# A change to a kernel

A Trainium2 kernel in raw Bass. Each change is traced through the code before it is run; then its result is given, and at the end why.

## The inputs

From the reference program:

~~~python
kernel_name = 'mk_gps_d1_gnn_r8_5b1157'
~~~

The reference program's inputs, by name, type and shape:

~~~text
x: float32 [1250, 768]
src: int32 [40000]
dst: int32 [40000]
edge_type_3: int32 [40000]
L0_gnn_W1: float32 [3, 768, 768]
L0_gnn_q1: float32 [768, 4]
L0_gnn_k1: float32 [768, 4]
L0_gnn_b1: float32 [768]
L0_gnn_W2: float32 [3, 768, 768]
L0_gnn_q2: float32 [768, 1]
L0_gnn_k2: float32 [768, 1]
L0_gnn_b2: float32 [768]
L0_mix_W_qkv: float32 [768, 2304]
L0_mix_b_qkv: float32 [2304]
L0_mix_W_out: float32 [768, 768]
L0_mix_b_out: float32 [768]
L0_ffn_weight_t: int8 [768, 768]
L0_ffn_bias: float32 [768]
~~~

## The kernel

This version passes the check below. Parts that the changes do not touch are left out, as marked.

~~~python
from contextlib import ExitStack
import concourse.bass as bass
from concourse import mybir
F32 = mybir.dt.float32
F16 = mybir.dt.float16
BF16 = mybir.dt.bfloat16
I32 = mybir.dt.int32
I8 = mybir.dt.int8
U16 = mybir.dt.uint16
ALU = mybir.AluOpType
ACT = mybir.ActivationFunctionType
AX = mybir.AxisListType
ds = bass.ds
P = 128
N = 1250
D = 768
E = 40000
# ... lines 18 to 20 left out
K6 = D // P
NB = -(-N // P)
# ... lines 23 to 27 left out
ND = NW * WD
# ... lines 29 to 31 left out
ET = 125
NT = E // ET
NP = NT // 2
# ... lines 35 to 45 left out
WN = 21
NWN = ND // WN
KN = WN * R
QN = NB * KN
QH = QN // 2
NTAB = 64
# ... lines 52 to 58 stand in the diff
A_STEP = 4096
MAGIC = 12582912.0
def build(nc, x, src, dst, et, W1, q1, k1, b1, W2, q2, k2, b2, Wqkv, bqkv, Wo, bo, wf, bf, W1t, W2t, out):
    ctx = ExitStack()
    with ctx:
        def sem(name):
            return ctx.enter_context(nc.semaphore(name))
        base = 16512
        used = [base]
        def keep(name, shape, dt, size):
            n = size
            for s in shape[1:]:
                n *= s
            t = nc.alloc_sbuf_tensor_at(name, shape, dt, offset=used[0])
            used[0] += -(-n // 32) * 32
            return t
        def place(name, shape, dt, offset):
            return nc.alloc_sbuf_tensor_at(name, shape, dt, offset=base + KEEP + -(-offset // 32) * 32)
# ... lines 77 to 79 left out
        pat = keep("pat", [P, QN], U16, 2)
        iota_l = keep("iota_l", [P, P], F16, 2)
        neg_w = keep("neg_w", [P, NWN], F32, 4)
        kcol = keep("kcol", [P, NB, R * H], F32, 4)
        kcol_leak = keep("kcol_leak", [P, NB, R * H], F32, 4)
        mkt = keep("mkt", [P, H, NW], F32, 4)
        stat = keep("stat", [P, 2, 2, 6], F32, 4)
        mv = keep("mv", [P, 2, 2], F32, 4)
        rstd = keep("rstd", [P, 2, 1], F32, 4)
        bq_col = keep("bq_col", [P, K6], F32, 4)
        cst = keep("cst", [P, 4], F32, 4)
        vare = keep("vare", [P, 2, 1], F32, 4)
        fmv = keep("fmv", [P, NDB, 2], F32, 4)
# ... lines 93 to 99 stand in the diff
        wqk2_hi = keep("wqk2_hi", [P, K6, 2 * R], F16, 2)
        wqk2_lo = keep("wqk2_lo", [P, K6, 2 * R], F16, 2)
        codeT = keep("codeT", [P, NT], F32, 4)
        sloT = keep("sloT", [P, NT], F32, 4)
        assert used[0] <= base + KEEP, used
        xt_hi = place("xt_hi", [P, K6, NPAD], F16, 0)
        xt_lo = place("xt_lo", [P, K6, NPAD], F16, 15360)
# ... lines 107 to 130 left out
        bsum = place("bsum", [P, D], F32, 182272)
        b2_bc0 = place("b2_bc0", [P, D], F32, 173056)
# ... lines 133 to 138 stand in the diff
        hn = [place(f"hn{j}", [P, NDB, CW], F32, 72288 + 15360 * j) for j in range(2)]
        kq2 = place("kq2", [2 * R, NPAD], F32, 82944)
        CT = place("CT", [P, NWN, NB, R, WN], U16, 127008)
        assert 127008 + NWN * QN * 2 <= 202900
# ... lines 143 to 148 left out
        e_flt = place("e_flt", [P, 3, 3, ET], F32, 102816)
        e_key = place("e_key", [P, 3, ET], F32, 107328)
        tmm = place("tmm", [P, 3, 2], F32, 108832)
        tbc = place("tbc", [P, 3, 2, NTAB], F32, 108864)
        srow = place("srow", [NTAB, 2, NT], F32, 110400)
        wlo = place("wlo", [NTAB, 2], F32, 112960)
        tix = place("tix", [NTAB, 2, NT], F32, 112992)
# ... lines 156 to 162 stand in the diff
        e_lo = place("e_lo", [P, 3, ET], F32, 121440)
# ... lines 164 to 211 left out
        def scratch(name, shape, dt):
            return nc.dram_tensor(name, shape, dt, kind="Internal").ap()
        acc_d = scratch("acc_d", (NPAD, D), F32)
        xr_d = scratch("xr_d", (H, R, NB, P, HD), F32)
        x2_d = scratch("x2_d", (R, NB, P, 2 * D), F16)
        kq_d = scratch("kq_d", (2 * R * H, NPAD), F32)
# ... lines 218 to 224 stand in the diff
        y_d = scratch("y_d", (ND, D), F32)
        def sub(t, i):
            v = t[:, ds(i, 1)]
# ... lines 228 to 231 left out
        consts_done = sem("consts_done")
# ... lines 233 to 245 left out
        g_done = sem("g_done")
# ... lines 247 to 282 left out
        e_row = sem("e_row")
        e_base = sem("e_base")
        tab_st = sem("tab_st")
        tab_in = sem("tab_in")
        kbc_in = sem("kbc_in")
# ... lines 288 to 293 stand in the diff
        ct_out = [sem(f"ct_out{j}") for j in range(2)]
# ... lines 295 to 350 left out
        def weights_free(eng, c):
            if c < C_Q:
                eng.wait_ge(g_done, NB * (c + 1))
            elif c < C_O:
                eng.wait_ge(q_done, 3 * NRG * (c - C_Q + 1))
            else:
                eng.wait_ge(g_done, NB * (c - 1))
        CH = chunks()
        def w1_segments():
            out, p = [], 0
            while p < NW // 2:
# ... lines 362 to 365 left out
                    q += 1
# ... lines 367 to 380 stand in the diff
        def load_windows(sp, w0, w1, which):
# ... lines 382 to 401 left out
        def store_h(sp, h, parts=(0, 1)):
# ... lines 403 to 430 left out
        def _(sp):
            for a, arr in enumerate((src, dst, et)):
                rows = arr.rearrange("(t e) -> t e", e=ET)
                sp.dma_start(e_int[:, 0:2, a, :], rows[0:2 * P, :].rearrange("(c p) e -> p c e", p=P)).then_inc(e_in, 16)
                sp.dma_start(e_int[0:NT - 2 * P, 2, a, :], rows[2 * P:NT, :]).then_inc(e_in, 16)
            sp.wait_ge(consts_done, 1)
# ... lines 437 to 446 left out
                sp.dma_start(wst[c % 2][:, :, :], CH[c]).then_inc(w_in[c % 2], 16)
# ... lines 448 to 454 stand in the diff
            chunk_load(3)
            for c in range(2):
                if c == 1:
                    chunk_load(4)
                with sp.Fori(0, NB // 2) as ii:
                    store_window(sp, W_K + c * (NB // 2) + ii, cb, 0)
            for c in range(2):
                chunk_load(5 + c)
                with sp.Fori(0, NB // 2) as ii:
# ... lines 464 to 469 stand in the diff
            sp.dma_start(qkn2[:, :, 0:1], q2.rearrange("(k p) h -> p k h", p=P), allow_slow_non_contiguous=True).then_inc(qkn_in, 16)
# ... lines 471 to 475 left out
                sp.dma_start(wt[t % 3][:, :], w[t // K6 % R, t % K6 * P:(t % K6 + 1) * P, :]).then_inc(wt_in[t % 3], 16)
# ... lines 477 to 494 stand in the diff
            sp.dma_start(kq_d[:, :], kq[:, :]).then_inc(kq_st, 16)
            for m in range(2):
# ... lines 497 to 504 stand in the diff
                with sp.Fori(0, NB // 2) as ii:
                    for j in range(2):
                        i = 2 * ii + j
                        sp.wait_ge(g_free, 4 * NB + c * NB + i + 3)
                        sp.dma_start(acc_d[ds(i * P, P), c * CW:(c + 1) * CW], sub(X, i)[:, c * CW:(c + 1) * CW]).then_inc(acc_out, 16)
# ... lines 510 to 519 left out
            for p0, p1, chunk in w1_segments():
                with sp.Fori(p0, p1) as wi:
                    for jw in range(2):
                        w = 2 * wi + jw
                        sp.wait_ge(mb_done, w + 3)
                        sp.dma_start(mb_d[ds(w, 1), :, :].rearrange("o p n -> (o p) n"), mb[jw][0:WK, :]).then_inc(mb_out[jw], 16)
# ... lines 526 to 638 left out
        def _(pool):
            pool.memset(X[:, NB - 1, :], 0.0).then_inc(consts_done, 1)
# ... lines 641 to 646 left out
            pool.memset(V[:, :, :, P:P + 1].rearrange("p b k o -> p (b k) o"), 1.0).then_inc(consts_done, 1)
            pool.wait_ge(consts_done, 2)
            pool.affine_select(out=ident[:, :], in_=ident[:, :], compare_op=ALU.not_equal, fill=1.0, base=0,
                               pattern=[[-1, P]], channel_multiplier=1).then_inc(consts_done, 1)
            pool.wait_ge(consts_done, 3)
            pool.tensor_copy(ident16[:, :], ident[:, :]).then_inc(consts_done, 1)
# ... lines 653 to 655 left out
            pool.affine_select(out=ltri[:, :], in_=ones[0:NTAB, 0:NTAB], compare_op=ALU.is_gt, fill=0.0, base=0,
                               pattern=[[1, NTAB]], channel_multiplier=-1).then_inc(e_const, 1)
# ... lines 658 to 661 left out
            pool.tensor_copy(identb[:, :], ident[:, :]).then_inc(consts_done, 1)
            def w_lo_part(c):
                pool.wait_ge(w_hi_done, c + 1)
                if c >= 2:
                    weights_free(pool, c - 2)
                pool.tensor_tensor(w_lo[c % 2][:, :, :], wst[c % 2][:, :, :], w_hi[c % 2][:, :, :], ALU.subtract).then_inc(w_lo_done, 1)
            def rstd_part(j, n, mean_var, out, rows=P):
                pool.wait_ge(mv_done, n + 1)
                pool.tensor_tensor(vare[0:rows, j, :], mean_var[0:rows, 1:2], cst[0:rows, 0:1], ALU.add).then_inc(vare_done, 1)
                pool.wait_ge(vare_done, n + 1)
                pool.tensor_tensor(out[0:rows, :], vare[0:rows, j, :], cst[0:rows, 1:2], ALU.pow).then_inc(rstd_done, 1)
            with pool.Fori(0, NB // 2) as ii:
                for j in range(2):
# ... lines 675 to 689 stand in the diff
            for n in range(K6 * NRG):
                g, p6 = n // K6, n % K6
                pool.wait_ge(y_hi, n + 1)
                pool.tensor_tensor(yt_lo[:, p6, g * RG:(g + 1) * RG], yv[n % 2][:, :], yt_hi[:, p6, g * RG:(g + 1) * RG],
                                   ALU.subtract).then_inc(y_lo, 1)
            w_lo_part(C_X)
            w_lo_part(C_X + 1)
            for m in range(2, 2 * R):
                w_lo_part(C_X + m)
            pool.wait_ge(g_done, 12 * NB)
# ... lines 700 to 713 left out
            pool.wait_ge(g_done, 18 * NB)
            for r in range(1, R):
                pool.memset(x2[r][:, :, 2 * D:2 * D + 1], 1.0).then_inc(one_done, 1)
            for g in range(NG):
                for r in range(R):
                    with pool.Fori(0, NB // 2) as ss:
                        for j in range(2):
# ... lines 721 to 723 left out
                            pool.tensor_tensor(pl2[j][:, 0:GW], p2[j][:, :], ph2[j][:, 0:GW], ALU.subtract).then_inc(plo_done, 1)
# ... lines 725 to 730 left out
            for b in range(NDB):
                pool.wait_ge(f_step, 3 * b + 1)
                pool.tensor_tensor(fx[0:DB, b, :], fx[0:DB, b, :], bf_bc[0:DB, :], ALU.add).then_inc(fb_done, 1)
        @block.scalar
        def _(act):
# ... lines 736 to 742 left out
            with act.Fori(0, NB // 2) as ii:
                for j in range(2):
                    for hf in range(2):
                        n = 2 * (2 * ii + j) + hf
                        act.wait_ge(tr_done, n + 1)
                        act.activation(xt_hi[:, 3 * hf:3 * hf + 3, ds((2 * ii + j) * P, P)],
                                       ps[:, 2 * j + hf, 0:3 * P].rearrange("p (k n) -> p k n", k=3), ACT.Copy).then_inc(th_done, 1)
            act.sem_inc(ct_ev, 1)
            act.sem_inc(ct_out[0], 16)
            act.sem_inc(ct_out[1], 16)
            def window_out(w, bank, stage, u, stored):
# ... lines 754 to 759 stand in the diff
                        n = c * NB + 2 * ii + j
                        act.wait_ge(g_free, n + 3)
                        act.wait_ge(kv_out, n + 1)
                        act.activation(ev_m[j][:, :], ev_t[j][:, :], ACT.Relu, scale=-1.0).then_inc(kv_m, 1)
                        act.wait_ge(kv_m, n + 1)
                        act.activation(ev_m[j][:, :], ev_m[j][:, :], ACT.Exp, scale=-1.0).then_inc(kv_e, 1)
# ... lines 766 to 781 stand in the diff
                        act.wait_ge(q_out, n + 1)
# ... lines 783 to 799 stand in the diff
                if n >= 2:
                    act.wait_ge(y_v, n - 1)
# ... lines 802 to 807 stand in the diff
            act.activation(wqk2_hi[:, :, :], ps[:, 5, 0:K6 * 2 * R].rearrange("p (k n) -> p k n", k=K6), ACT.Copy).then_inc(wqk_step, 1)
# ... lines 809 to 812 left out
            act.activation(kcol_leak[:, :, :], kcol[:, :, :], ACT.Copy, scale=0.2).then_inc(kl_done, 1)
            act.sem_inc(ev_out[0], 16)
            act.sem_inc(ev_out[1], 16)
            act.sem_inc(mb_out[0], 16)
            act.sem_inc(mb_out[1], 16)
            act.sem_inc(mb_done, 2)
            act.sem_inc(mt_tr, 2)
# ... lines 820 to 824 left out
            def xr_part(n, k, j):
                act.wait_ge(ev_out[j], 16 * k + 16)
                act.wait_ge(g_done, 6 * NB + n + 1)
                act.activation(ev[j][:, :], ps[:, 6 + j, 0:CW], ACT.Copy).then_inc(g_free, 1)
            def mask(w, jw):
                act.wait_ge(mt_tr, w + 1)
                act.activation(mt[jw][:, :, :].rearrange("p a (u k) -> p u a k", u=2),
                               CT[:, ds(2 * w, 2), :, :, :].rearrange("p u a r d -> p u a (r d)"),
                               ACT.Relu, bias=cst[:, 3:4], scale=BIG).then_inc(mt_done, 1)
# ... lines 834 to 966 left out
        def _(dve):
# ... lines 968 to 986 left out
            dve.wait_ge(consts_done, 2)
# ... lines 988 to 1008 left out
            dve.wait_ge(consts_done, 5)
            dve.tensor_copy(pat[:, :], patf[:, :]).then_inc(pat_done, 1)
# ... lines 1011 to 1014 left out
            dve.tensor_copy(srow[:, 1, :], ps[0:NTAB, 7, 0:NT]).then_inc(e_row, 1)
            dve.wait_ge(e_const, 1)
            dve.wait_ge(e_row, 1)
            dve.tensor_scalar(wrk[:, :], srow[:, 0, :], wlo[:, 1:2], None, ALU.is_le).then_inc(e_row, 1)
            dve.wait_ge(e_row, 2)
            dve.scalar_tensor_tensor(ovl[:, :], srow[:, 1, :], wlo[:, 0:1], wrk[:, :], ALU.is_ge, ALU.mult).then_inc(e_row, 1)
            dve.wait_ge(e_row, 3)
            dve.scalar_tensor_tensor(srow[:, 0, :], ovl[:, :], -1000.0, tix[:, 1, :], ALU.mult, ALU.add)
            dve.tensor_tensor(srow[:, 1, :], ovl[:, :], tix[:, 0, :], ALU.mult).then_inc(e_row, 1)
            dve.wait_ge(e_row, 4)
            dve.tensor_reduce(tab[:, 3:4], srow[:, 0, :], AX.X, ALU.min)
            dve.tensor_reduce(tab[:, 4:5], srow[:, 1, :], AX.X, ALU.max).then_inc(e_row, 1)
            dve.wait_ge(e_row, 5)
            dve.tensor_scalar(tab[:, 0:1], tab[:, 3:4], float(NP - 3), None, ALU.min).then_inc(e_base, 1)
            dve.wait_ge(e_base, 1)
            dve.tensor_tensor(tab[:, 5:6], tab[:, 4:5], tab[:, 0:1], ALU.subtract).then_inc(e_base, 1)
            dve.wait_ge(e_base, 2)
            dve.tensor_scalar(tab[:, 1:2], tab[:, 5:6], 3.0, None, ALU.max).then_inc(e_row, 1)
            dve.wait_ge(e_tr, 2)
# ... lines 1034 to 1040 stand in the diff
                    dve.bn_stats(stat[0:rows, j, hf, :], src[0:rows, hf * CW:(hf + 1) * CW]).then_inc(st_done, 1)
                dve.wait_ge(st_done, 2 * n + 2)
                dve.memset(tick[:, j:j + 1], 0.0)
                dve.bn_aggr(mean_var[0:rows, :], stat[0:rows, j, :, :].rearrange("p a b -> p (a b)")).then_inc(mv_done, 1)
            def lo_half(i, j, hf):
                dve.wait_ge(th_done, 2 * i + hf + 1)
                dve.tensor_tensor(xt_lo[:, 3 * hf:3 * hf + 3, ds(i * P, P)],
                                  ps[:, 2 * j + hf, 0:3 * P].rearrange("p (k n) -> p k n", k=3),
                                  xt_hi[:, 3 * hf:3 * hf + 3, ds(i * P, P)], ALU.subtract).then_inc(tl_done, 1)
            with dve.Fori(0, NB // 2) as ii:
                for j in range(2):
                    row_stats(sub(X, 2 * ii + j), j, 2 * ii + j, mv[:, j, :])
                for j in range(2):
# ... lines 1054 to 1056 left out
                    dve.tensor_scalar(xn[j][:, :], sub(X, i), mv[:, j, 0:1], rstd[:, j, :], ALU.subtract, ALU.mult).then_inc(ln_done, 1)
# ... lines 1058 to 1060 left out
            dve.sem_inc(oh_free, OHS // 2 - 1)
            def one_hots(w, tile0, count, first):
                with dve.Fori(0, count) as jj:
                    slot = (first + jj) % (OHS // 2) * 2
# ... lines 1065 to 1074 stand in the diff
            dve.wait_ge(bias_in, 64)
            dve.wait_ge(tab_in, 16)
            dve.wait_ge(pat_done, 1)
            count_part(0)
            for c in range(2):
                with dve.Fori(0, NB // 2) as ii:
                    for j in range(2):
                        n = c * NB + 2 * ii + j
                        dve.wait_ge(g_done, n + 1)
                        dve.wait_ge(kv_out, n + 1)
                        dve.tensor_tensor(ev_t[j][:, :], ps[:, 6 + j, 0:CW], bk_bc[:, c * CW:(c + 1) * CW], ALU.add).then_inc(g_free, 1)
                        if j == 0:
                            count_part(W_K + c * (NB // 2) + ii + 1)
                    for j in range(2):
                        n = c * NB + 2 * ii + j
                        dve.wait_ge(kv_e, n + 1)
                        dve.scalar_tensor_tensor(sub(KF, 2 * ii + j)[:, c * CW:(c + 1) * CW], ev_t[j][:, :], 0.0, ev_m[j][:, :],
                                                 ALU.max, ALU.add).then_inc(kv_out, 1)
            for c in range(2):
                with dve.Fori(0, NB // 2) as ii:
                    for j in range(2):
                        i = 2 * ii + j
                        n = (2 + c) * NB + i
                        dve.wait_ge(g_done, n + 1)
# ... lines 1099 to 1104 stand in the diff
            dve.tensor_copy(spread[:, :, :].rearrange("p k (u n) -> p (k u) n", u=2),
                            ident[0:2 * K6, 0:2 * K6].unsqueeze(2).to_broadcast([2 * K6, 2 * K6, P // 2])).then_inc(kvd_done, 1)
            dve.wait_ge(kvd_done, 1)
            for p6 in range(K6):
                o = p6 % 3 * (P + 1)
                for hf in range(2):
                    h0, h1 = 64 * hf, 64 * hf + 64
# ... lines 1112 to 1123 stand in the diff
                        dve.wait_ge(q_out, n + 1)
                        dve.tensor_scalar(q_t[g % 2][:, :], ps[:, g, 0:RG], sub(bq_col, 3 * c + fb), None, ALU.add).then_inc(q_free, 1)
                        if g % 2:
                            for g2 in (g - 1, g):
                                n2 = (3 * c + fb) * NRG + g2
# ... lines 1129 to 1135 stand in the diff
            def invert(g):
                dve.wait_ge(r_step, g + 1)
                dve.reciprocal(rden[:, g * RG:(g + 1) * RG], rden[:, g * RG:(g + 1) * RG]).then_inc(r_step, 1)
            for g in range(NRG):
# ... lines 1140 to 1143 left out
                if g == 0:
                    count_part(W_A)
                for p6 in range(K6):
                    n = K6 * g + p6
# ... lines 1148 to 1155 stand in the diff
            dve.tensor_tensor(wqk2_lo[:, :, :], ps[:, 5, 0:K6 * 2 * R].rearrange("p (k n) -> p k n", k=K6), wqk2_hi[:, :, :],
                              ALU.subtract).then_inc(wqk_step, 1)
            dve.wait_ge(kc_done, 1)
            dve.tensor_copy(kcol[:, :, :], ps[:, 4, 0:NB * 2 * R * H].rearrange("p (i n) -> p i n", i=NB)[:, :, R * H:2 * R * H]).then_inc(kc_free, 1)
            for c in range(2):
                with dve.Fori(0, NB // 2) as ii:
                    for j in range(2):
                        i = 2 * ii + j
                        dve.wait_ge(g_done, 4 * NB + c * NB + i + 1)
                        dve.tensor_tensor(sub(X, i)[:, c * CW:(c + 1) * CW], ps[:, 6 + j, 0:CW], sub(X, i)[:, c * CW:(c + 1) * CW],
                                          ALU.add).then_inc(g_free, 1)
            dve.sem_inc(mk_step, 10)
            dve.wait_ge(kbc_in, 96)
            def maxima(w, jw):
                dve.wait_ge(mb_done, w + 3)
                dve.wait_ge(mk_step, 5 * w + 10)
                for h in range(H):
# ... lines 1173 to 1176 left out
                    dve.tensor_tensor_reduce(out=tt_junk[h % 2][0:WK, :], in0=kbc[0:WK, h, :], in1=mb[jw][0:WK, :], scale=1.0, scalar=2 * BIG,
                                             op0=ALU.subtract, op1=ALU.max, accum_out=mk4[jw][0:WK, h:h + 1]).then_inc(mk_step, 1)
            def keep_maxima(w, jw):
                dve.wait_ge(mk_step, 5 * w + 14)
                dve.tensor_copy(mkt[0:WK, :, ds(w, 1)].rearrange("p h o -> p (h o)"), mk4[jw][0:WK, :]).then_inc(mk_step, 1)
# ... lines 1182 to 1185 left out
            def softmax_tables(t0, nh, tr_count, q_sem, q_count, mr, qr, al, al2, mx, mx2, tq):
# ... lines 1187 to 1191 left out
                for r in range(R):
                    dve.tensor_tensor(al[0:NW, r, :, :].rearrange("p h (u d) -> p h u d", u=2),
                                      mr[0:NW, :, :].rearrange("p h (u r d) -> p h u r d", u=2, r=R)[:, :, :, r, :],
                                      qv[:, r, :, :].rearrange("p h (u d) -> p h u d", u=2), ALU.add).then_inc(t_step, 1)
                dve.wait_ge(t_step, t0 + 4)
                flat = al[0:NW, :, :, :].rearrange("p a b c -> p (a b c)")
                dve.scalar_tensor_tensor(al2[0:NW, :, :, :].rearrange("p a b c -> p (a b c)"), flat, 0.2, flat, ALU.mult, ALU.max).then_inc(t_step, 1)
# ... lines 1199 to 1203 left out
                dve.scalar_tensor_tensor(mx[0:NW, :, :], mx2[0:NW, :, :], 1e-2 * BIG, mx2[0:NW, :, :], ALU.is_gt, ALU.mult).then_inc(t_step, 1)
                dve.wait_ge(t_step, t0 + 8)
                tv = tq[0:NW, :, :, :].rearrange("p s (r h) d -> p s r h d", r=R)
                for r in range(R):
                    dve.tensor_tensor(tv[:, 0, r, :, :], qv[:, r, :, :], mx[0:NW, :, :], ALU.subtract).then_inc(t_step, 1)
# ... lines 1209 to 1287 left out
            def group_out(g):
                dve.wait_ge(mm_done, H * R * NB + (g + 1) * R * NB + 2)
                for b in range(2):
                    k = 8 * g + 4 * b
                    bank = 4 * (g % 2) + 2 * b
# ... lines 1293 to 1353 left out
            def block_out(b):
                dve.wait_ge(fb_done, b + 1)
                dve.wait_ge(f_mm, b + 1)
                for hf in range(2):
                    cols = slice(hf * CW, (hf + 1) * CW)
                    dve.scalar_tensor_tensor(fx[0:DB, b, cols], ps[0:DB, 4 + 2 * (b % 2) + hf, 0:CW], 0.02 * 0.01, fx[0:DB, b, cols],
                                             ALU.mult, ALU.add).then_inc(f_out, 1)
# ... lines 1361 to 1365 left out
        def _(pe):
            pe.wait_ge(consts_done, 4)
# ... lines 1368 to 1376 left out
            pe.wait_ge(e_row, 6)
            pe.wait_ge(e_const, 1)
            pe.matmul(ps[0:NTAB, 4, 0:1], ltri[:, :], tab[:, 1:2], start=True, stop=True).then_inc(e_tr, 1)
# ... lines 1380 to 1388 left out
            def product(c, t_hi, t_lo, i, bank):
                hi, lo = w_hi[c % 2], w_lo[c % 2]
                for k in range(K6):
                    a_hi, a_lo = t_hi[:, k, ds(i * P, P)], t_lo[:, k, ds(i * P, P)]
                    pe.matmul(ps[:, bank, 0:CW], a_hi, hi[:, k, :], start=(k == 0), stop=False)
                    pe.matmul(ps[:, bank, 0:CW], a_hi, lo[:, k, :], start=False, stop=False)
# ... lines 1395 to 1403 stand in the diff
                            mm = pe.matmul(ps[:, bank + q, 0:QH], oh_p[0:ET, ds(slot, 1), :].rearrange("p o n -> p (o n)"),
                                             oh_q[0:ET, ds(slot, 1), q * QH:(q + 1) * QH].rearrange("p o n -> p (o n)"),
                                             start=start and u == 0, stop=stop and u == 1, skip_group_check=True)
# ... lines 1407 to 1413 stand in the diff
                tile(count - 1, False, True).then_inc(ct_cnt, 1)
            pe.wait_ge(tab_in, 16)
            for c in range(4):
                pe.wait_ge(w_lo_done, c + 1)
                with pe.Fori(0, NB // 2) as ii:
                    for j in range(2):
                        n = c * NB + 2 * ii + j
# ... lines 1421 to 1431 stand in the diff
                o = p6 % 3 * (P + 1)
                for b in range(NB):
                    rows = P if b < NB - 1 else TAIL
                    last = pe.matmul(ps[:, 4 + p6 // 3, o:o + P + 1], KF[0:rows, b, p6 * P:(p6 + 1) * P], V[0:rows, b, p6, :],
# ... lines 1436 to 1441 stand in the diff
                for k in range(K6):
# ... lines 1443 to 1451 left out
            pe.wait_ge(ct_ev, W_Q + 1)
            for c in range(2):
# ... lines 1454 to 1464 stand in the diff
                                n = (3 * c + fb) * NRG + g
# ... lines 1466 to 1471 left out
                    if c == 0 and fb == 0:
                        pe.wait_ge(kvd_done, 2)
# ... lines 1474 to 1484 stand in the diff
                    last = pe.matmul(ps[0:2 * K6, g, 0:RG], zm[:, p6, :], QF[:, p6, g * RG:(g + 1) * RG], start=(p6 == 0), stop=(p6 == K6 - 1))
# ... lines 1486 to 1488 left out
            for n in range(K6 * NRG):
                g, p6 = n // K6, n % K6
                if p6 == 0:
# ... lines 1492 to 1494 left out
                pe.matmul(ps[:, n % 2, 0:RG], kvd[:, p6, :], QF[:, p6, g * RG:(g + 1) * RG], start=True, stop=True)
# ... lines 1496 to 1504 stand in the diff
                    for k in range(K6):
# ... lines 1506 to 1522 left out
            pe.wait_ge(ct_ev, NWN + 1)
            for c in range(2):
                cc = C_O + c
                pe.wait_ge(w_lo_done, cc + 1)
                with pe.Fori(0, NB // 2) as ii:
                    for j in range(2):
                        pe.wait_ge(g_free, 4 * NB + c * NB + 2 * ii + j + 1)
                        product(cc, yt_hi, yt_lo, 2 * ii + j, 6 + j).then_inc(g_done, 1)
# ... lines 1531 to 1541 left out
            for p0, p1, chunk in w1_segments():
# ... lines 1543 to 1545 left out
                with pe.Fori(p0, p1) as wi:
                    for jw in range(2):
                        w = 2 * wi + jw
                        after = p1 < NW // 2 or jw == 0
                        if chunk[jw] is not None:
                            for j in range(2):
                                pe.wait_ge(g_free, 6 * NB + 2 * w + j + 1)
                                product(C_X + chunk[jw], xt_hi, xt_lo, 2 * w + j - NB * chunk[jw], 6 + j).then_inc(g_done, 1)
# ... lines 1554 to 1613 left out
            def unit_products2(g, r, s, j, first):
# ... lines 1615 to 1617 left out
                for b in range(2):
                    bank = 4 * (g % 2) + 2 * b
# ... lines 1620 to 1691 left out
~~~

## The check

Each version is built for the chip and then run in the instruction-level simulator with its race detector on. The run must end, and the outputs must be finite and agree with the reference within bounds. A version can fail by a data race, a semaphore race, a deadlock, NaN or inf, wrong values, a read of memory that it has not written, or a refusal by the build. The simulator fills memory that was never written with NaN and refuses most reads of bytes that still belong to an earlier tile.

## Change 1, to the kernel above

~~~diff
--- before.py
+++ after.py
@@ -52,7 +52,7 @@
 GN = GW // WN
 NG = ND // GW
 M2_0 = 1
-KEEP = 9856
+KEEP = 9088
 WT_TILES = 2 * R * K6
 PW = 25
 OHS = 8
@@ -93,7 +93,7 @@
         frstd = keep("frstd", [P, NDB, 1], F32, 4)
         tick = keep("tick", [P, 2], F32, 4)
         ones = keep("ones", [P, P], F32, 4)
-        tabrow = keep("tabrow", [1, 4 * NTAB], I32, 4)
+        tabrow = keep("tabrow", [1, NTAB], I32, 4)
         zm = keep("zm", [P, K6, 2 * K6], F32, 4)
         wqk_hi = keep("wqk_hi", [P, K6, 2 * R * H], F16, 2)
         wqk_lo = keep("wqk_lo", [P, K6, 2 * R * H], F16, 2)
@@ -133,6 +133,8 @@
         oh_q = place("oh_q", [P, OHS, QN], F16, 190720)
         oh_p = place("oh_p", [P, OHS, P], F16, 200800)
         cb = [place(f"cb{j}", [P, QN], U16, 185344 + 1280 * j) for j in range(2)]
+        gap_b = place("gap_b", [P, 2, 2 * P], F16, 187904)
+        gap_c = place("gap_c", [P, 2, 2 * P], F16, 157952)
         cc_ = [place(f"cc{j}", [P, QN], U16, 145408 + 1280 * j) for j in range(2)]
         ev = [place(f"ev{j}", [P, CW], F32, 67584 + 1536 * j) for j in range(2)]
         ev2 = [place(f"ev2_{j}", [P, 2, CW], F16, 67584 + 1536 * j) for j in range(2)]
@@ -156,7 +158,7 @@
         ovl = place("ovl", [NTAB, NT], F32, 115552)
         wrk = place("wrk", [NTAB, NT], F32, 116832)
         tab = place("tab", [NTAB, 8], F32, 118112)
-        tabi = place("tabi", [NTAB, 4], I32, 118144)
+        tabi = place("tabi", [NTAB, 1], I32, 118144)
         ltri = place("ltri", [NTAB, NTAB], F32, 118176)
         e_blk = place("e_blk", [P, 3, ET], F32, 118432)
         e_code = place("e_code", [P, 3, ET], F32, 119936)
@@ -218,7 +220,7 @@
         kq2_d = scratch("kq2_d", (2 * R, NPAD), F32)
         mb_d = scratch("mb_d", (NW, WK, ND), BF16)
         ct_d = scratch("ct_d", (P, NWN, QN), U16)
-        tab_d = scratch("tab_d", (1, 4 * NTAB), I32)
+        tab_d = scratch("tab_d", (1, NTAB), I32)
         tq_d = scratch("tq_d", (2, R * H, ND), F32)
         tq2_d = scratch("tq2_d", (2, R, ND), F32)
         h_d = scratch("h_d", (ND, D), F32)
@@ -288,6 +290,8 @@
         blk_done = sem("blk_done")
         pat_done = sem("pat_done")
         oh_rdy = sem("oh_rdy")
+        lo_abs = sem("lo_abs")
+        lo_rdy = sem("lo_rdy")
         oh_free = sem("oh_free")
         ct_cnt = sem("ct_cnt")
         ct_ev = sem("ct_ev")
@@ -367,14 +371,15 @@
                 out.append((p, q, (chunk(2 * p), chunk(2 * p + 1))))
                 p = q
             return out
-        def window(eng, w, with_tile0=True):
-            tile0 = eng.value_load(tabrow[0:1, ds(4 * w, 1)], min_val=0, max_val=NP - 3) if with_tile0 else None
-            count = eng.value_load(tabrow[0:1, ds(4 * w + 1, 1)], min_val=3, max_val=NP)
-            first = eng.value_load(tabrow[0:1, ds(4 * w + 2, 1)], min_val=0, max_val=NWN * NP)
+        def window(eng, w):
+            word = eng.value_load(tabrow[0:1, ds(w, 1)], min_val=0, max_val=(NWN * NP << 16) + (NP << 8) + NP)
+            tile0 = eng.snap(word & 255, min_val=0, max_val=NP - 3)
+            count = eng.snap((word >> 8) & 255, min_val=3, max_val=NP)
+            first = eng.snap(word >> 16, min_val=0, max_val=NWN * NP)
             return tile0, count, first
-        W_K, W_V, W_Q, W_A = 0, 2 * (NB // 2), 6 * (NB // 2), 6 * (NB // 2) + 2 * K6 + 1
-        def att_window(n):
-            return W_A + n - n // 4 if n % 4 != 3 and W_A + n - n // 4 < NWN else None
+        W_K, W_V, W_S, W_Q, W_R, W_A = 0, NB, 3 * NB, 3 * NB + 2, 3 * NB + 2 + 3 * K6, 3 * NB + 3 + 3 * K6
+        ATT_STEPS = (0, 3, 5, 8, 11, 13, 16, 19, 21)
+        assert W_A + len(ATT_STEPS) == NWN
         def store_window(sp, w, stage, u):
             sp.wait_ge(ct_ev, w + 2)
             sp.dma_start(ct_d[:, ds(w, 1), :].rearrange("p o n -> p (o n)"), stage[u][:, :]).then_inc(ct_out[u], 16)
@@ -448,7 +453,7 @@
             chunk_load(0)
             chunk_load(1)
             sp.wait_ge(e_row, 7)
-            sp.dma_start(tab_d.rearrange("o (w c) -> (o w) c", c=4), tabi[:, :]).then_inc(tab_st, 16)
+            sp.dma_start(tab_d.rearrange("o w -> w o"), tabi[:, :]).then_inc(tab_st, 16)
             sp.wait_ge(tab_st, 16)
             sp.dma_start(tabrow[:, :], tab_d[:, :]).then_inc(tab_in, 16)
             chunk_load(2)
@@ -464,6 +469,8 @@
                     for u in range(2):
                         store_window(sp, W_V + 2 * (c * (NB // 2) + ii) + u, cb, u)
             chunk_load(7)
+            for u in range(2):
+                store_window(sp, W_S + u, cb, u)
             sp.wait_ge(kvs_done, 2)
             sp.dma_start(qkn[:, :, 0, :], q1.rearrange("(k p) h -> p k h", p=P), allow_slow_non_contiguous=True).then_inc(qkn_in, 16)
             sp.dma_start(qkn[:, :, 1, :], k1.rearrange("(k p) h -> p k h", p=P), allow_slow_non_contiguous=True).then_inc(qkn_in, 16)
@@ -477,18 +484,19 @@
             for t in range(3):
                 wq_load(t)
             for q in range(K6):
-                store_window(sp, W_Q + 2 * q, cc_, 0)
+                store_window(sp, W_Q + 3 * q, cc_, 0)
+                store_window(sp, W_Q + 3 * q + 1, cc_, 1)
                 for t in range(3 * q + 3, 3 * q + 6):
                     wq_load(t)
-                store_window(sp, W_Q + 2 * q + 1, cc_, 1)
+                store_window(sp, W_Q + 3 * q + 2, cc_, 0)
             for t in range(WT_TILES // 2 + 3, WT_TILES // 2 + 6):
                 wq_load(t)
-            store_window(sp, W_A - 1, cc_, 0)
+            store_window(sp, W_R, cc_, 0)
             for t in range(WT_TILES // 2 + 6, WT_TILES // 2 + 9):
                 wq_load(t)
             for n in range(K6 * NRG):
-                if att_window(n) is not None:
-                    store_window(sp, att_window(n), cc_, (att_window(n) - W_A) % 2)
+                if n in ATT_STEPS:
+                    store_window(sp, W_A + ATT_STEPS.index(n), cc_, (1 + ATT_STEPS.index(n)) % 2)
                 if n % 2 and WT_TILES // 2 + 9 + n // 2 < WT_TILES:
                     wq_load(WT_TILES // 2 + 9 + n // 2)
             sp.wait_ge(kr_out, NRG)
@@ -497,8 +505,8 @@
                 weights_load(sp, m)
             sp.wait_ge(kq_st, 16)
             sp.wait_ge(y_lo, K6 * NRG + 2)
-            sp.wait_ge(ct_out[0], 16 * 36 + 16)
-            sp.wait_ge(ct_out[1], 16 * 24 + 16)
+            sp.wait_ge(ct_out[0], 16 * 38 + 16)
+            sp.wait_ge(ct_out[1], 16 * 22 + 16)
             for w0 in range(2, NWN, 10):
                 load_windows(sp, w0, min(w0 + 10, NWN), 1)
             for c in range(2):
@@ -675,15 +683,16 @@
                     rstd_part(j, 2 * ii + j, mv[:, j, :], rstd[:, j, :])
             w_lo_part(0)
             w_lo_part(1)
+            w_lo_part(2)
+            w_lo_part(3)
+            w_lo_part(4)
             pool.wait_ge(bias_in, 64)
+            pool.wait_ge(g_done, 4 * NB)
             pool.tensor_tensor(bsum[:, :], bsum[:, :], b2_bc0[:, :], ALU.add).then_inc(xb_done, 1)
             pool.wait_ge(xb_done, 1)
             pool.wait_ge(ln_done, NB)
             with pool.Fori(0, NB) as i:
                 pool.tensor_tensor(sub(X, i), sub(X, i), bsum[:, :], ALU.add).then_inc(xb_done, 1)
-            w_lo_part(2)
-            w_lo_part(3)
-            w_lo_part(4)
             w_lo_part(5)
             w_lo_part(6)
             w_lo_part(7)
@@ -754,6 +763,25 @@
                 act.wait_ge(ct_cnt, w + 1)
                 act.wait_ge(ct_out[u], 16 * stored + 16)
                 act.activation(stage[u][:, :].rearrange("p (q n) -> p q n", q=2), ps[:, bank:bank + 2, 0:QH], ACT.Copy).then_inc(ct_ev, 1)
+            act.sem_inc(lo_rdy, 2)
+            def low_hots(w, gap):
+                tile0, count, first = window(act, w)
+                with act.Fori(0, count) as jj:
+                    t = nc.s_assert_within(2 * (tile0 + jj), 0, NT - 2, skip_runtime_bounds_check_because="tile0 + count <= NP for every window of the table")
+                    act.wait_ge(oh_free, first + jj + 1)
+                    act.wait_ge(lo_rdy, first + jj + 1)
+                    for u in range(2):
+                        last = act.activation(gap[0:ET, ds((first + jj) % 2, 1), u * P:(u + 1) * P].rearrange("p o n -> p (o n)"), iota_l[0:ET, :], ACT.Abs,
+                                              bias=sloT[0:ET, ds(t + u, 1)], scale=-1.0)
+                    last.then_inc(lo_abs, 1)
+                    act.wait_ge(lo_abs, first + jj + 1)
+                    act.activation(oh_p[0:ET, ds((first + jj) % (OHS // 2) * 2, 2), :].rearrange("p o n -> p (o n)"),
+                                   gap[0:ET, ds((first + jj) % 2, 1), :].rearrange("p o n -> p (o n)"),
+                                   ACT.Relu, bias=ones[0:ET, 0:1], scale=-1.0).then_inc(lo_rdy, 1)
+            act.wait_ge(tab_in, 16)
+            act.wait_ge(e_row, 7)
+            act.wait_ge(consts_done, 5)
+            low_hots(0, gap_b)
             for c in range(2):
                 with act.Fori(0, NB // 2) as ii:
                     for j in range(2):
@@ -766,16 +794,26 @@
                         if j == 0:
                             w = W_K + c * (NB // 2) + ii
                             window_out(w, 0, cb, 0, w)
+                            low_hots(w + 1, gap_b)
                 w_hi_part(c + 2)
             for c in range(2):
                 with act.Fori(0, NB // 2) as ii:
                     m = c * (NB // 2) + ii
                     for u in range(2):
-                        window_out(W_V + 2 * m + u, 2 * u, cb, u, m + (W_V if u == 0 else 0))
+                        low_hots(W_V + 2 * m + u + 1, gap_b)
+                        window_out(W_V + 2 * m + u, 2 - 2 * u, cb, u, m + (W_V if u == 0 else 0))
                 w_hi_part(c + 4)
+            low_hots(W_S + 1, gap_b)
+            window_out(W_S, 2, cb, 0, 10 + W_V)
+            window_out(W_S + 1, 0, cb, 1, 10)
+            low_hots(W_Q, gap_b)
             for c in range(2):
                 with act.Fori(0, 3) as fb:
-                    window_out(W_Q + 2 * (3 * c + fb), 6, cc_, 0, 20 + 3 * c + fb)
+                    q = 3 * c + fb
+                    window_out(W_Q + 3 * q, 6, cc_, 0, 21 + 2 * q)
+                    low_hots(W_Q + 3 * q + 1, gap_c)
+                    window_out(W_Q + 3 * q + 1, 6, cc_, 1, 11 + q)
+                    low_hots(W_Q + 3 * q + 2, gap_c)
                     for g in range(NRG):
                         n = (3 * c + fb) * NRG + g
                         act.wait_ge(q_free, n + 5)
@@ -783,17 +821,19 @@
                         act.activation(q_m[g % 2][:, :], q_t[g % 2][:, :], ACT.Relu, scale=-1.0).then_inc(q_mm, 1)
                         act.wait_ge(q_mm, n + 1)
                         act.activation(q_m[g % 2][:, :], q_m[g % 2][:, :], ACT.Exp, scale=-1.0).then_inc(q_ee, 1)
-                    window_out(W_Q + 2 * (3 * c + fb) + 1, 6, cc_, 1, 10 + 3 * c + fb)
+                    window_out(W_Q + 3 * q + 2, 6, cc_, 0, 22 + 2 * q)
+                    low_hots(W_Q + 3 * q + 3, gap_c)
                 w_hi_part(C_O + c)
             def y_hi_part(n):
                 g, p6 = n // K6, n % K6
                 act.wait_ge(y_v, n + 1)
                 act.activation(yt_hi[:, p6, g * RG:(g + 1) * RG], yv[n % 2][:, :], ACT.Copy).then_inc(y_hi, 1)
-            window_out(W_A - 1, 6, cc_, 0, 26)
+            window_out(W_R, 6, cc_, 0, 33)
+            low_hots(W_A, gap_c)
             def att_out(n):
-                if n >= 0 and att_window(n) is not None:
-                    k = att_window(n) - W_A
-                    window_out(W_A + k, 6, cc_, k % 2, k // 2 + (16 if k % 2 else 27))
+                if n in ATT_STEPS:
+                    k = ATT_STEPS.index(n)
+                    window_out(W_A + k, 6, cc_, (1 + k) % 2, k // 2 + (34 if k % 2 else 17))
             for n in range(K6 * NRG):
                 att_out(n - 1)
                 act.wait_ge(y_done, n + 1)
@@ -802,6 +842,8 @@
                 act.activation(rbc[n % 2][:, :], ps[:, 2 + n % 2, 0:RG], ACT.Copy).then_inc(rbc_done, 1)
                 if n >= 1:
                     y_hi_part(n - 1)
+                    if n + 1 in ATT_STEPS:
+                        low_hots(W_A + ATT_STEPS.index(n + 1), gap_c)
             y_hi_part(K6 * NRG - 1)
             act.wait_ge(wt_used, WT_TILES)
             act.activation(wqk_hi[:, :, :], ps[:, 4, 0:K6 * 2 * R * H].rearrange("p (k n) -> p k n", k=K6), ACT.Copy).then_inc(wqk_step, 1)
@@ -1034,7 +1076,10 @@
             dve.tensor_copy(tab[:, 2:3], ps[0:NTAB, 4, 0:1]).then_inc(e_base, 1)
             dve.wait_ge(e_base, 3)
             dve.wait_ge(e_row, 6)
-            dve.tensor_copy(tabi[:, :], tab[:, 0:4]).then_inc(e_row, 1)
+            dve.scalar_tensor_tensor(tab[:, 6:7], tab[:, 1:2], 256.0, tab[:, 0:1], ALU.mult, ALU.add)
+            dve.tensor_copy(tab[:, 7:8], tab[:, 2:3]).then_inc(e_base, 1)
+            dve.wait_ge(e_base, 4)
+            dve.tensor_copy(tabi[:, :].bitcast(U16), tab[:, 6:8]).then_inc(e_row, 1)
             dve.wait_ge(x_in, 32)
             def row_stats(src, j, n, mean_var, rows=P):
                 for hf in range(2):
@@ -1065,10 +1110,8 @@
                     t = nc.s_assert_within(2 * (tile0 + jj), 0, NT - 2, skip_runtime_bounds_check_because="tile0 + count <= NP for every window of the table")
                     dve.wait_ge(oh_free, first + jj + 1)
                     for u in range(2):
-                        dve.tensor_scalar(oh_q[0:ET, ds(slot + u, 1), :].rearrange("p o n -> p (o n)"), pat[0:ET, :],
-                                          codeT[0:ET, ds(t + u, 1)], neg_w[0:ET, ds(w, 1)], ALU.subtract, ALU.is_equal)
-                        last = dve.tensor_scalar(oh_p[0:ET, ds(slot + u, 1), :].rearrange("p o n -> p (o n)"), iota_l[0:ET, :],
-                                                 sloT[0:ET, ds(t + u, 1)], None, ALU.is_equal)
+                        last = dve.tensor_scalar(oh_q[0:ET, ds(slot + u, 1), :].rearrange("p o n -> p (o n)"), pat[0:ET, :],
+                                                 codeT[0:ET, ds(t + u, 1)], neg_w[0:ET, ds(w, 1)], ALU.subtract, ALU.is_equal)
                     last.then_inc(oh_rdy, 1)
             def count_part(w):
                 one_hots(w, *window(dve, w))
@@ -1099,6 +1142,7 @@
                         dve.tensor_tensor(sub(V, i)[:, 3 * c:3 * c + 3, 0:P], ps[:, 6 + j, 0:CW].rearrange("p (k n) -> p k n", k=3),
                                           bk_bc[:, D + c * CW:D + (c + 1) * CW].rearrange("p (k n) -> p k n", k=3), ALU.add).then_inc(g_free, 1)
                         count_part(W_V + 2 * (c * (NB // 2) + ii) + j + 1)
+            count_part(W_S + 1)
             dve.wait_ge(kvs_done, 2)
             dve.memset(kvd[:, :, :], 0.0)
             dve.memset(zm[:, :, :], 0.0)
@@ -1112,12 +1156,14 @@
                     dve.tensor_copy(kvd[h0:h1, p6, h0:h1], ps[h0:h1, 4 + p6 // 3, o + h0:o + h1])
                     last = dve.tensor_copy(zm[h0:h1, p6, 2 * p6 + hf:2 * p6 + hf + 1], ps[h0:h1, 4 + p6 // 3, o + P:o + P + 1])
             last.then_inc(kvd_done, 1)
+            count_part(W_Q)
             dve.wait_ge(xb_done, NB + 1)
-            dve.wait_ge(ct_out[0], 16 * 20 + 16)
-            dve.wait_ge(ct_out[1], 16 * 10 + 16)
+            dve.wait_ge(ct_out[0], 16 * 21 + 16)
+            dve.wait_ge(ct_out[1], 16 * 11 + 16)
             for c in range(2):
                 with dve.Fori(0, 3) as fb:
-                    count_part(W_Q + 2 * (3 * c + fb) + 1)
+                    count_part(W_Q + 3 * (3 * c + fb) + 1)
+                    count_part(W_Q + 3 * (3 * c + fb) + 2)
                     for g in range(NRG):
                         n = (3 * c + fb) * NRG + g
                         dve.wait_ge(q_done, n + 1)
@@ -1129,7 +1175,7 @@
                                 dve.wait_ge(q_ee, n2 + 1)
                                 dve.scalar_tensor_tensor(sub(QF, 3 * c + fb)[:, g2 * RG:(g2 + 1) * RG], q_t[g2 % 2][:, :], 0.0, q_m[g2 % 2][:, :],
                                                          ALU.max, ALU.add).then_inc(q_out, 1)
-                    count_part(W_Q + 2 * (3 * c + fb) + 2)
+                    count_part(W_Q + 3 * (3 * c + fb) + 3)
             for g in range(NRG):
                 dve.wait_ge(r_mm, g + 1)
                 dve.tensor_scalar(rden[:, g * RG:(g + 1) * RG], ps[0:2 * K6, g, 0:RG], 1e-6, None, ALU.max).then_inc(r_step, 1)
@@ -1148,8 +1194,8 @@
                     dve.wait_ge(rbc_done, n + 1)
                     dve.wait_ge(y_lo, n + 1)
                     dve.tensor_tensor(yv[n % 2][:, :], ps[:, n % 2, 0:RG], rbc[n % 2][:, :], ALU.mult).then_inc(y_v, 1)
-                    if att_window(n) is not None and att_window(n) + 1 < NWN:
-                        count_part(att_window(n) + 1)
+                    if n + 2 in ATT_STEPS:
+                        count_part(W_A + ATT_STEPS.index(n + 2))
             dve.wait_ge(wqk_step, 2)
             dve.tensor_tensor(wqk_lo[:, :, :], ps[:, 4, 0:K6 * 2 * R * H].rearrange("p (k n) -> p k n", k=K6), wqk_hi[:, :, :],
                               ALU.subtract).then_inc(wqk_step, 1)
@@ -1395,9 +1441,11 @@
                     last = pe.matmul(ps[:, bank, 0:CW], a_lo, hi[:, k, :], start=False, stop=(k == K6 - 1))
                 return last
             pe.wait_ge(tl_done, 2 * NB + 4)
-            def count_window(w, bank, count, first):
+            def count_window(w, bank, out_first, table):
+                _, count, first = table
                 def tile(jj, start, stop):
                     pe.wait_ge(oh_rdy, first + jj + 1)
+                    pe.wait_ge(lo_rdy, first + jj + 3)
                     for u in range(2):
                         slot = (first + jj) % (OHS // 2) * 2 + u
                         for q in range(2):
@@ -1407,7 +1455,7 @@
                         if u == 0:
                             mm.then_inc(oh_free, 1)
                     return mm
-                pe.wait_ge(ct_ev, w + 1)
+                pe.wait_ge(ct_ev, w + 1 - out_first)
                 tile(0, True, False)
                 with pe.Fori(1, count - 1) as jj:
                     tile(jj, False, False)
@@ -1421,11 +1469,11 @@
                         w = W_K + c * (NB // 2) + ii if c < 2 else W_V + 2 * ((c - 2) * (NB // 2) + ii) + j
                         counted = c >= 2 or j == 0
                         if counted:
-                            _, count, first = window(pe, w, False)
+                            table = window(pe, w)
                         pe.wait_ge(g_free, n + 1)
                         product(c, xt_hi, xt_lo, 2 * ii + j, 6 + j).then_inc(g_done, 1)
                         if counted:
-                            count_window(w, 0 if c < 2 else 2 * j, count, first)
+                            count_window(w, 0 if c < 2 else 2 - 2 * j, c >= 2, table)
             pe.wait_ge(kv_out, 2 * NB + 2)
             pe.wait_ge(g_free, 4 * NB + 2)
             for p6 in range(K6):
@@ -1436,6 +1484,7 @@
                                      start=(b == 0), stop=(b == NB - 1))
                 if p6 % 3 == 2:
                     last.then_inc(kvs_done, 1)
+                    count_window(W_S + p6 // 3, 2 - 2 * (p6 // 3), 1, window(pe, W_S + p6 // 3))
             def wq_tile(t):
                 r, nb = t // K6 % R, t % K6
                 pe.wait_ge(wt_in[t % 3], 16 * (t // 3 + 1))
@@ -1454,11 +1503,12 @@
                 cc = C_Q + c
                 pe.wait_ge(w_lo_done, cc + 1)
                 for fb in range(3):
-                    wa = W_Q + 2 * (3 * c + fb)
-                    of_wa, of_wb = window(pe, wa, False)[1:], window(pe, wa + 1, False)[1:]
+                    wa = W_Q + 3 * (3 * c + fb)
                     for k in range(K6):
-                        if k == K6 // 2:
-                            count_window(wa, 6, *of_wa)
+                        if k in (2, 4):
+                            count_window(wa + k // 2 - 1, 6, 0, table)
+                        if k in (0, 2, 4):
+                            table = window(pe, wa + k // 2)
                         w_h, w_l = w_hi[cc % 2][:, k, fb * P:(fb + 1) * P], w_lo[cc % 2][:, k, fb * P:(fb + 1) * P]
                         for step, (w, t) in enumerate(((w_h, xt_hi), (w_h, xt_lo), (w_l, xt_hi))):
                             for g in range(NRG):
@@ -1474,11 +1524,11 @@
                         pe.wait_ge(qkn_in, 64)
                     for t in range(3 * (3 * c + fb), 3 * (3 * c + fb) + 3):
                         wq_tile(t)
-                    count_window(wa + 1, 6, *of_wb)
-            of_w = window(pe, W_A - 1, False)[1:]
+                    count_window(wa + 2, 6, 0, table)
+            table = window(pe, W_R)
             for t in range(WT_TILES // 2, WT_TILES // 2 + 3):
                 wq_tile(t)
-            count_window(W_A - 1, 6, *of_w)
+            count_window(W_R, 6, 0, table)
             pe.wait_ge(q_out, 2 * 3 * NRG + 2)
             for g in range(NRG):
                 for p6 in range(K6):
@@ -1496,9 +1546,9 @@
                 pe.matmul(ps[:, 2 + n % 2, 0:RG], spread[:, p6, :], rden[:, g * RG:(g + 1) * RG], start=True, stop=True).then_inc(y_done, 1)
                 if n % 2 and WT_TILES // 2 + 6 + n // 2 < WT_TILES:
                     wq_tile(WT_TILES // 2 + 6 + n // 2)
-                if att_window(n) is not None:
-                    wa = att_window(n)
-                    count_window(wa, 6, *window(pe, wa, False)[1:])
+                if n in ATT_STEPS:
+                    wa = W_A + ATT_STEPS.index(n)
+                    count_window(wa, 6, 0, window(pe, wa))
             def node_columns(hi, lo, n):
                 for i in range(NB):
                     o = ps[:, 4, i * n:(i + 1) * n]
~~~

### Trace

1. Hunks in order.
   - `KEEP` 9856→9088; `tabrow` becomes 64 words.
   - `gap_b` and `gap_c`, each [P,2,256] F16, are placed at 187904 and 157952.
   - `tabi` and `tab_d` shrink to one word per window.
   - `lo_abs` and `lo_rdy` are new semaphores.
   - `window` unpacks one word; the `W_*` bases and `ATT_STEPS` are renumbered.
   - SP: table store, `W_S`, Q and attention stores, `ct_out` totals.
   - Pool: `w_lo_part(2..4)` move ahead of `bsum`.
   - ACT: `low_hots` now writes `oh_p`; new `window_out` arguments.
   - DVE: packs the table, drops the `oh_p` write, has new `count_part` places.
   - PE: `count_window` waits on `lo_rdy` and takes `out_first`; banks 2−2j; new window places.

2. Space. `tabrow` falls from 1024 to 256 bytes, 768 less, and `KEEP` falls by exactly 768, so the assert keeps its margin. `cb` ends at 185344+2·1280=187904, where `gap_b` starts; it ends at 188928, below `oh_q` at 190720. `cc_` ends at 147968, below `gap_c`. Other tenants of those bytes may be in left-out lines 107–130.

3. Packing. NT=320, NP=160. `tab[:, 6:7]` is count·256+tile0, at most 160·256+157=41117, which fits U16; `tab[:, 7:8]` is first, at most 9600. Both are exact in fp32. `tabi.bitcast(U16)` is [64,2]: the low half is column 6, the high half first, matching `word & 255`, `(word >> 8) & 255`, `word >> 16`. The word stays below 2^31. Is column 6 read too early? `e_base` 4 is on the following copy on the same FIFO queue, and the reads of columns 0 to 2 follow `e_row` 6 and `e_base` 3. `e_row` still reaches 7 for SP. The store views `tab_d` as 64 rows of one element; the size-1 inner dimension leaves a unit-step run. Legal as printed.

4. Window numbering. NB=10: W_K=0, W_V=10, W_S=30, W_Q=32, W_R=50, W_A=51, plus 9 steps makes NWN=60. Stage counts: `cb0` 10+10+1=21, `cb1` 10+1=11; `cc0` 12+1+4=17, `cc1` 6+5=11. Totals are 38 and 22, the two constants SP waits for. `stored` arguments: W_S gives 20 and 10; Q gives 21+2q, 11+q, 22+2q; W_R gives 33; attention k=0 gives 17 on stage 1, k=1 gives 34 on stage 0. All agree with the number of earlier stores.

5. Ring of `oh_p`. `oh_free` starts at 3. Tile T waits for T+1, so tile T−3 has issued its increment on u=0, and in-order matmuls make tile T−4 complete; its slot pair is (T%4)·2. Both ACT and DVE use this wait. PE waits `oh_rdy` T+1 and `lo_rdy` T+3, and `lo_rdy` starts at 2, so tile T's Relu is done. The DVE `sem_inc` precedes any PE increment because PE needs `oh_rdy`; no wait has two candidate increments.

6. Ring of `gap`. Tile T waits `lo_rdy >= T+1`, meaning Relu of T−2 completed; slot T%2 is then free. The Relu waits `lo_abs` T+1, on the second Abs of an ACT queue that the Trainium skill's PSUM page calls strict FIFO. Values: |iota−slo| is an integer and Relu(1−that) is 1 only at equality, exact in F16. The bias operands are fp32 [125,1] columns.

7. First reads by ACT. `tabrow` is covered by `tab_in` 16. `ones`, `iota_l`, `sloT` rest on `consts_done` 5 and `e_row` 7; their writers are in left-out lines. DVE increments `e_row` to 7 late in its setup, so setup writes by DVE lie ahead of it.

8. Could K windows deadlock? ACT at ii=0 runs kv for n=0, `window_out(0)`, then `low_hots(1)`. PE runs product 1, then product 2 (needs `g_free` 3, given by DVE's add for n=0), then counts window 1 with `ct_ev` 2 met. DVE is then in `count_part(1)`. Both producers advance with PE. At ii=4 of c=1, `low_hots(10)` needs PE in chunk 2, hence `w_lo_part(2)`; `w_hi_part(2)` was issued after c=0, so it is not behind that call.

9. V windows. ACT does `low_hots(11)` before `window_out(10)`. PE counts 11 in banks 0,1 with `ct_ev >= 11`, met by windows 0 to 9. Window 12 in banks 2,3 waits 12, so window 10 is out. Window 10 itself starts in banks 2,3 while window 9 is in 0,1. No bank is reused early. `chunk_load(6)` can use the staging buffer after `w_lo_part(4)`, and that now precedes Pool's `g_done` 4·NB wait, so SP does not sit behind the end of V.

10. W_S. Window 30 uses banks 2,3 after window 28 left them, 31 uses 0,1 after 29. The kv sums sit in banks 4,5. ACT runs `low_hots(31)`, both outs, then `low_hots(32)`. PE passes `ct_ev` 33 before the Q matmuls touch the low banks. DVE reaches `count_part(32)` after `kvs_done` 2, which PE posts before window 31. Closed.

11. Q step q=0. PE counts 32 at k=2, 33 at k=4 (`ct_ev` 34), 34 after the wq tiles (`ct_ev` 35). ACT: out 32, hots 33, out 33, hots 34, then q activations. DVE's `count_part(34)` precedes its q adds, but PE reaches window 34 without the current step's `q_free`. SP loads wt tiles 3 to 5 between stores 33 and 34, after PE used 0 to 2. At q=5 the next table is 50=W_R on all three engines. `table` is consumed before reassignment at k=2 and k=4.

12. Attention. DVE fills window 51 in g=0, PE counts it at n=0, ACT takes it out at n=1. For step 3: DVE fills at n=1 after `y_v` 2; ACT's `low_hots(52)` is at n=2 after `y_hi_part(1)`; PE at n=3 has `y_v` 2 available. Suspicion: DVE at n=11 fills window 56 for PE n=13, which crosses n=12 and its left-out g=2 wait. The former schedule filled at n=10 for n=12, crossing the same boundary, so that wait needs nothing DVE does after n=10's fill except ordinary `y_v`, and n=11's `y_v` precedes the new fill. The last, n=21, is taken out at n=22.

13. `CT` reuse over `gap_c` and `oh_p`. SP's waits for 38 and 22 stores imply all outs, hence all counts and their Relus, before `load_windows` from window 2.

14. Forecast. The riskiest new access is ACT's write of `oh_p` against PE's reads; `act.wait_ge(oh_free, first + jj + 1)` closes it, and `pe.wait_ge(lo_rdy, first + jj + 3)` closes the other direction. What remains is the hidden tenants of the gap bytes. The version is expected to pass.

Verdict before the run: it passes the check (chance of passing: 77 in 100).

### Result

The version passed the check. It also gave the right result on a Trainium2 chip.

## Why change 1 passed

A near version deadlocked:

~~~text
DeadlockException: Deadlock detected!
simulate(): machine quiescent with 49 timeline(s) still parked — deadlock:
  core 0 I-1644: parked on SemWait { wait: SyncWait { sync_type: semaphore, id: 132, ant_name: Some("y_hi"), wait_mode: sem_ge_imm, wait_value: Some(2), wait_reg: None }, receive_overhead_ns: 35 }
  core 0 I-18037: parked on SemWait { wait: SyncWait { sync_type: semaphore, id: 131, ant_name: Some("y_v"), wait_mode: sem_ge_imm, wait_value: Some(2), wait_reg: None }, receive_overhead_ns: 29 }
[cut]
~~~

From that version to this one:

~~~diff
--- before.py
+++ after.py
@@ -843,6 +843,6 @@
                 if n >= 1:
                     y_hi_part(n - 1)
-                    if n - 1 in ATT_STEPS and n - 1 != ATT_STEPS[-1]:
-                        low_hots(W_A + ATT_STEPS.index(n - 1) + 1, gap_c)
+                    if n + 1 in ATT_STEPS:
+                        low_hots(W_A + ATT_STEPS.index(n + 1), gap_c)
             y_hi_part(K6 * NRG - 1)
             act.wait_ge(wt_used, WT_TILES)
@@ -1195,6 +1195,6 @@
                     dve.wait_ge(y_lo, n + 1)
                     dve.tensor_tensor(yv[n % 2][:, :], ps[:, n % 2, 0:RG], rbc[n % 2][:, :], ALU.mult).then_inc(y_v, 1)
-                    if n in ATT_STEPS and n != ATT_STEPS[-1]:
-                        count_part(W_A + ATT_STEPS.index(n) + 1)
+                    if n + 2 in ATT_STEPS:
+                        count_part(W_A + ATT_STEPS.index(n + 2))
             dve.wait_ge(wqk_step, 2)
             dve.tensor_tensor(wqk_lo[:, :, :], ps[:, 4, 0:K6 * 2 * R * H].rearrange("p (k n) -> p k n", k=K6), wqk_hi[:, :, :],
~~~

The near version broke in the attention loop, where a window of pairs is produced ahead of its count. `act.wait_ge(oh_free, first + jj + 1)` and its DVE twin let a producer run only three pairs into a new window until PE counts that window. A longer window therefore holds DVE and ACT until PE reaches the counting step, so PE must reach it on results already posted.

Here `if n + 2 in ATT_STEPS` makes DVE fill window 52 at n=1, after posting `y_v` 2. ACT runs `low_hots(52)` at n=2, after `y_hi_part(1)`. PE counts window 52 at n=3.

The near version used `n in ATT_STEPS` on DVE and `n - 1 in ATT_STEPS` on ACT. DVE entered window 52 at n=0 with `y_v` at 1, and ACT entered it at n=1 before `y_hi_part(1)`. The message fits: one timeline waits for `y_v` 2 (likely PE before its n=3 matmul into bank 1, on a left-out wait), and one for `y_hi` 2, which is Pool's n=1 subtraction. On that reading, and with window 52 longer than three pairs, PE needs `y_v` 2, and DVE cannot post it until PE counts. The rule comes from the code: a bounded ring's producer, if its fill can be longer than the free slots, must first post whatever its consumer needs to arrive.

The trace in hindsight. Step 12 decided the case: "DVE fills at n=1 after y_v 2", ACT's fill after `y_hi_part(1)`, and PE at n=3 with `y_v` 2 available. The two fills are what the near version placed differently; PE's count at n=3 is the same in both. Step 14 named the `oh_p` accesses as riskiest instead, which the near version's hang does not bear on.

Step 12's argument across n=12 leaned on the former schedule and an unseen wait. Steps 2 and 7 left other tenants of the gap bytes and the setup writers to left-out lines, and step 11's claim about `q_free` also rests on left-out waits. The simulator pass settles these doubts for the simulated run; the chip's right result is separate evidence.

To carry over. When filling a bounded ring is moved to another step of a loop shared by several engines, check that each producer has already posted every semaphore value the consumer needs to reach the step where it drains that fill.
